# A change to a kernel

A Trainium2 kernel in Tile for eight cores. Each change is traced through the code before it is run; then its result is given, and at the end why.

## The inputs

From the reference program:

~~~python
kernel_name = 'mk_decoder_preln_d1_seqx_r4_e0352e'
~~~

The reference program's inputs, by name, type and shape, before any split over the cores:

~~~text
x: bfloat16 [4, 512, 256]
ctx_1024: bfloat16 [4, 1601, 256]
L0_attn_Wq: bfloat16 [256, 1024]
L0_attn_Wk: bfloat16 [256, 1024]
L0_attn_Wv: bfloat16 [256, 1024]
L0_attn_Wo: bfloat16 [1024, 256]
L0_attn_bo: bfloat16 [256]
L0_attn_rel_pos_bias: bfloat16 [16, 256]
L0_xattn_Wq: bfloat16 [256, 256]
L0_xattn_bq: bfloat16 [256]
L0_xattn_Wkv: bfloat16 [512, 256]
L0_xattn_bkv: bfloat16 [512]
L0_xattn_q_gamma: bfloat16 [16]
L0_xattn_k_gamma: bfloat16 [16]
L0_ffn_classifier_weight: bfloat16 [40, 256]
L0_ffn_e_score_correction_bias: bfloat16 [40]
L0_ffn_gate_up_proj: bfloat16 [40, 256, 256]
L0_ffn_down_proj: bfloat16 [32, 256, 128]
~~~

## The kernel

This version passes the check below.

~~~python
from concourse import mybir
import concourse.bass as bass
from contextlib import ExitStack
F = mybir.dt.float32
B = mybir.dt.bfloat16
I32 = mybir.dt.int32
AF = mybir.ActivationFunctionType
OP = mybir.AluOpType
AX = mybir.AxisListType.X
PSUM = bass.MemoryType.PSUM
DRAM = bass.MemoryType.DRAM
RMS_EPS = 1.1920928955078125e-07
def input_shard_spec():
    b = (("core_a", "core_b"), None, None)
    return {"x": b, "ctx_1024": b}
def kernel(tc, ins, outs):
    with ExitStack() as es:
        _body(tc, tc.nc, {k: v[:] for k, v in ins.items()}, outs, es)
def _body(tc, nc, ins, outs, es):
    def pool(name, bufs, stack=es, **k):
        return stack.enter_context(tc.tile_pool(name=name, bufs=bufs, **k))
    cst = pool("cst", 1)
    wk = pool("wk", 1)
    pt = pool("pt", 1)
    psX = {n: pool("ps" + n, 1, space=PSUM) for n in ("xa", "xb", "gA", "gB")}
    psW = pool("psW", 1, space=PSUM)
    psA = pool("psA", 1, space=PSUM)
    drm = pool("drm", 1, space=DRAM)
    early_es = ExitStack()
    ear = pool("ear", 1, stack=early_es)
    V, S, G, T = nc.vector, nc.scalar, nc.gpsimd, nc.tensor
    def ap(t, off, dims):
        a = t[:]
        return bass.AP(a.tensor, a.offset + off, dims)
    x = ins["x"][0]
    xnv = x.rearrange("(c k p) d -> c p k d", p=128, k=2)
    xov = x.rearrange("(c p two) d -> two p c d", p=128, two=2)
    xkt = [ear.tile([128, 2, 256], B, name=f"xkt{c}") for c in range(2)]
    xo = cst.tile([128, 2, 256], B, name="xo")
    rpb = ear.tile([16, 256], B, name="rpb")
    w3 = {n: ear.tile([128, 2, 1024], B, name="w" + n) for n in ("Wk", "Wq", "Wv")}
    ctxT = ear.tile([128, 2, 1664], B, name="ctxT")
    WkvT = ear.tile([128, 2, 512], B, name="WkvT")
    WqxT = cst.tile([128, 2, 256], B, name="WqxT")
    WcT = cst.tile([128, 2, 64], B, name="WcT")
    WcT2 = cst.tile([128, 2, 16], B, name="WcT2")
    WgT = [cst.tile([128, 2, 2048], B, name=f"WgT{i}") for i in range(4)]
    WdT = [cst.tile([128, 1, 2048], B, name=f"WdT{i}") for i in range(4)]
    ctx = ins["ctx_1024"][0]
    TR = nc.sync.dma_start_transpose
    E_ = mybir.EngineType
    es.enter_context(tc.manual_schedule(engines={E_.SP}))
    ms = ExitStack()
    ms.enter_context(tc.manual_schedule())
    S.preload_act_table_set("natural_log_exp_and_others")
    nc.sync.dma_start(out=rpb[:], in_=ins["L0_attn_rel_pos_bias"])
    nc.sync.dma_start(out=xkt[0][:], in_=xnv[0])
    nc.sync.dma_start(out=xkt[1][:], in_=xnv[1])
    def ldw(n):
        nc.sync.dma_start(out=w3[n][:], in_=ins["L0_attn_" + n].rearrange("(c p) n -> p c n", p=128))
    ldw("Wk")
    ldw("Wq")
    warm = cst.tile([128, 512], B, name="warm")
    V.memset(warm[:], 0.0)
    wps = psA.tile([128, 512], F, name="a")
    for _ in range(9):
        T.matmul(wps[:], lhsT=warm[:, 0:128], rhs=warm[:], start=True, stop=True)
    hg = nc.gpsimd.partition_id() % 2
    pm = ear.tile([128, 3, 64], B, name="pm")
    flip = ear.tile([128, 128], B, name="flip")
    ident = cst.tile([128, 128], B, name="ident")
    G.memset(pm[:], 0.0)
    for k, base in enumerate((-126, -127, -126)):
        G.affine_select(out=pm[:, k], in_=pm[:, k], compare_op=OP.not_equal, fill=1.0, base=base, pattern=[[2, 64]], channel_multiplier=1)
    G.tensor_copy(flip[:], pm[:].rearrange("p a b -> p (a b)")[:, bass.ds(hg * 64, 128)])
    def bcast(name, src, n, p=None):
        t = (p or cst).tile([128, n], B, name=name)
        G.dma_start(out=t[:], in_=src.partition_broadcast(128))
        return t
    E = ear.tile([16, 256], B, name="E")
    S.activation(E[:], rpb[:], AF.Exp, scale=1.0 / 64)
    TB0 = ear.tile([16, 384], B, name="TB0")
    TB1 = ear.tile([16, 386], B, name="TB1")
    ps_ = E[:].ap[0][0]
    V.memset(TB0[:, 0:128], 0.0)
    V.memset(TB1[:, 0:129], 0.0)
    V.tensor_copy(TB0[:, 128:256], ap(E, 255, [[ps_, 16], [-2, 128]]))
    V.tensor_copy(TB0[:, 256:384], E[:, 0:1].to_broadcast([16, 128]))
    V.tensor_copy(TB1[:, 129:257], ap(E, 254, [[ps_, 16], [-2, 128]]))
    V.tensor_copy(TB1[:, 257:386], E[:, 0:1].to_broadcast([16, 129]))
    tbl = drm.tile([16, 2, 384], B, name="tbl")
    G.dma_start(out=tbl[:, 0, :], in_=TB0[:])
    G.dma_start(out=tbl[:, 1, :], in_=TB1[:, bass.ds(hg, 384)])
    G.dma_start(out=w3["Wv"][:], in_=ins["L0_attn_Wv"].rearrange("(c p) n -> p c n", p=128))
    EBT = ear.tile([128, 16, 320], B, name="EBT")
    nc.sync.dma_start(out=EBT[0:64], in_=ap(tbl, 1, [[1, 64], [768, 16], [1, 320]]))
    nc.sync.dma_start(out=EBT[64:128], in_=ap(tbl, 384 + 1, [[1, 64], [768, 16], [1, 320]]))
    bkv = cst.tile([128, 512], B, name="bkv")
    G.memset(ident[:], 1.0)
    G.affine_select(out=ident[:], in_=ident[:], compare_op=OP.is_equal, fill=0.0, base=0, pattern=[[-1, 128]], channel_multiplier=1)
    TR(out=WkvT[:], in_=ins["L0_xattn_Wkv"])
    TR(out=ctxT[:, :, 0:512], in_=ctx[0:512, :])
    Wo = ear.tile([128, 8, 256], B, name="Wo")
    nc.sync.dma_start(out=Wo[:], in_=ins["L0_attn_Wo"].rearrange("(c p) n -> p c n", p=128))
    TR(out=ctxT[:, :, 512:1024], in_=ctx[512:1024, :])
    TR(out=WqxT[:], in_=ins["L0_xattn_Wq"])
    TR(out=ctxT[:, :, 1024:1600], in_=ctx[1024:1600, :])
    VV = ear.tile([128, 4, 16, 65], B, name="VV")
    G.memset(VV[:, :, :, 64:65], 1.0)
    kbs = [ear.tile([128, 2, 16, 32], B, name=f"kb{i}") for i in range(3)]
    KxT = cst.tile([128, 13, 4, 128], B, name="KxT")
    Vx = cst.tile([128, 13, 16, 17], B, name="Vx")
    qbs = [cst.tile([128, 16, 32], B, name=f"qb{c}") for c in range(2)]
    bkview = bkv[:].rearrange("p (a two) -> p two a", two=2)
    eps5 = cst.tile([128, 1], F, name="eps5")
    epsr = cst.tile([128, 1], F, name="epsr")
    V.memset(eps5[:], 1e-5)
    V.memset(epsr[:], RMS_EPS)
    okt = cst.tile([128, 34], F, name="okt")
    rsum = cst.tile([128, 2, 16], F, name="rsum")
    okb = cst.tile([128, 2], B, name="okb")
    every_ok = cst.tile([128, 8, 2], B, name="every_ok")
    def ok_inputs():
        G.memset(okt[:, 33:34], 1.0)
        am = cst.tile([128, 33], F, name="am")
        G.tensor_scalar(am[:, 0:16], nm_["gqk"][:], 4.375, None, OP.is_le)
        G.tensor_scalar(am[:, 16:32], nm_["gqk"][:], -4.375, None, OP.is_ge)
        nm_["am"] = am
    def ok_late():
        am = nm_["am"]
        V.tensor_reduce(okt[:, 32:33], am[:, 0:32], axis=AX, op=OP.min)
        V.tensor_reduce(am[0:16, 32:33], rpb[:], axis=AX, op=OP.max, apply_absolute_value=True)
        V.tensor_scalar(okt[0:16, 33:34], am[0:16, 32:33], 1280.0, None, OP.is_le)
    def ok_sums(c):
        o = okt[:, 16 * c:16 * c + 16]
        G.tensor_scalar(o, rsum[:, c], 1e-20, None, OP.is_ge)
        lo = wk.tile([128, 16], F, name="oklo")
        G.tensor_scalar(lo[:], rsum[:, c], 1e20, None, OP.is_le)
        G.tensor_tensor(o, o, lo[:], OP.mult)
    def ok_send():
        with nc.allow_low_precision(reason="zeros and ones"):
            V.tensor_reduce(okb[:, 0:1], okt[:], axis=AX, op=OP.min)
        V.tensor_copy(okb[:, 1:2], okb[:, 0:1])
        with tc.collective(replica_groups=[list(range(8))], shared_outs=[every_ok[:]], sems=1) as cc:
            (recv,) = cc.sems
            cc.remote_dma_broadcast_einops(every_ok[:], okb[:], remote_sem=recv, repeat="R p f -> S p R f")
            cc.wait_inc(recv, 16, acquire=[every_ok[:]])
    okc = cst.tile([128, 1], B, name="okc")
    def ok_min():
        V.tensor_reduce(okc[:], every_ok[:, :, 0], axis=AX, op=OP.min)
    def ok_flag():
        p = big(F, (1, 1), "gB")
        T.matmul(p[:], lhsT=okc[:], rhs=ones1[:], start=True, stop=True)
        flag = cst.tile([1, 1], I32, name="flag")
        V.tensor_scalar(flag[:], p[:], 127.5, None, OP.is_lt)
        nm_["flag"] = flag
    ones1 = cst.tile([128, 1], B, name="ones1")
    V.memset(ones1[:], 1.0)
    QB = [cst.tile([128, 4, 4, 128], B, name=f"QB{c}") for c in range(2)]
    QP = [cst.tile([128, 4, 128], B, name=f"QP{c}") for c in range(2)]
    nm_ = {}
    xbs = []
    def mems():
        for k in range(3):
            G.memset(kbs[k][:].bitcast(F), 0.0)
        G.dma_start(out=bkv[:], in_=ins["L0_xattn_bkv"].partition_broadcast(128))
        G.dma_start(out=xo[:], in_=xov[bass.ds(hg, 1), :, :, :].rearrange("o p c d -> (o p) c d"))
        bo = nm_["bo"] = bcast("bo", ins["L0_attn_bo"], 256)
        nm_["bqx"] = bcast("bqx", ins["L0_xattn_bq"], 256)
        gq = bcast("gq", ins["L0_xattn_q_gamma"], 16)
        gk = bcast("gk", ins["L0_xattn_k_gamma"], 16)
        for c in range(2):
            G.memset(qbs[c][:].bitcast(F), 0.0)
        for c in range(2):
            G.memset(QB[c][:].bitcast(F), 0.0)
        G.memset(Vx[:, :, :, 16:17], 1.0)
        with nc.allow_non_contiguous_dma(reason="one row"):
            G.dma_start(out=ctxT[:, :, 1600:1601], in_=ctx[1600:1601, :].rearrange("o (c p) -> p c o", p=128))
        nm_["esb"] = bcast("esb", ins["L0_ffn_e_score_correction_bias"], 40)
        for c in range(2):
            xb = cst.tile([128, 256], F, name=f"xb{c}")
            G.tensor_tensor(xb[:], xo[:, c, :], bo[:], OP.add)
            xbs.append(xb)
        gqk = nm_["gqk"] = cst.tile([128, 16], F, name="gqk")
        G.tensor_tensor(gqk[:], gq[:], gk[:], OP.mult)
        G.tensor_scalar(gqk[:], gqk[:], 0.25, None, OP.mult)
        ok_inputs()
    def rsqrt_act(out, var, n, scale, eps, np_=128):
        t = wk.tile([128, n], F, name=f"lnv{n}", bufs=2)
        S.activation(t[0:np_], var, AF.Ln, scale=scale, bias=eps[0:np_])
        S.activation(out, t[0:np_], AF.Exp, scale=-0.5)
    mhalf = cst.tile([128, 1], F, name="mhalf")
    V.memset(mhalf[:], -0.5)
    def rsqrt_pool(out, var, eps):
        t = wk.tile([128, 1], F, name="ve", bufs=2)
        G.tensor_scalar(t[:], var, eps, None, OP.add)
        G.tensor_tensor(out, t[:], mhalf[:], OP.pow)
    def ln_gen(srcs, dsts, act=True):
        n = len(srcs)
        mv = wk.tile([128, n, 2], F, name=f"mv{n}", bufs=2)
        rs = wk.tile([128, n], F, name=f"rs{n}", bufs=2)
        for i, s in enumerate(srcs):
            st = wk.tile([128, 6], F, name="bst", bufs=2)
            V.bn_stats(st[:], s)
            V.bn_aggr(mv[:, i, :], st[:])
        yield
        if act:
            rsqrt_act(rs[:], mv[:, :, 1], n, 1.0, eps5)
        else:
            rsqrt_pool(rs[:], mv[:, 0, 1:2], 1e-5)
        for i, (s, d) in enumerate(zip(srcs, dsts)):
            V.tensor_scalar(d, s, mv[:, i, 0:1], rs[:, i:i + 1], OP.subtract, OP.mult)
    def ln(srcs, dsts, act=True):
        for _ in ln_gen(srcs, dsts, act):
            pass
    xT = ear.tile([128, 2, 512], B, name="xT")
    KT = ear.tile([128, 8, 512], B, name="KT")
    QT = ear.tile([128, 8, 256], B, name="QT")
    x1 = [cst.tile([128, 256], F, name=f"x1_{c}") for c in range(2)]
    x2 = [cst.tile([128, 256], F, name=f"x2_{c}") for c in range(2)]
    xps = xT[:].ap[0][0]
    ebs = EBT[:].ap[0][0]
    rot = [0]
    def big(dtype=F, shape=(128, 1024), tag=None):
        if tag is None:
            tag = ("xa", "xb")[rot[0] % 2]
            rot[0] += 1
        if tag == "w":
            return psW.tile(list(shape), dtype, name="w")
        return psX[tag].tile(list(shape), dtype, name="s" + tag)
    grot = [0]
    def gtag():
        grot[0] += 1
        return ("gA", "gB")[grot[0] % 2]
    def ev2(dst, src):
        n = dst.shape[1] // 2
        V.tensor_copy(dst[:, 0:n], src[:, 0:n])
        S.copy(dst[:, n:], src[:, n:])
    def lnT(c):
        xn = [wk.tile([128, 256], B, name=f"xn{i}") for i in range(2)]
        ln([xkt[c][:, i, :] for i in range(2)], [t[:] for t in xn])
        p = psA.tile([128, 2, 256], B, name="a")
        for d in range(2):
            for i in range(2):
                T.transpose(p[:, d, i * 128:(i + 1) * 128], xn[i][:, d * 128:(d + 1) * 128], flip[:])
        V.tensor_copy(xT[:, :, c * 256:(c + 1) * 256], p[:])
    def kproj(c, j0, n, tag, cp):
        p = big(F, (128, n, 256), tag)
        for j in range(n):
            for d in range(2):
                T.matmul(p[:, j, :], lhsT=w3["Wk"][:, d, (j0 + j) * 128:(j0 + j + 1) * 128], rhs=xT[:, d, c * 256:(c + 1) * 256], start=d == 0, stop=d == 1)
        cp(KT[:, j0:j0 + n, c * 256:(c + 1) * 256], p[:])
    def qproj(c, j0, n, tag, cp):
        p = big(F, (128, n, 128), tag)
        for j in range(n):
            for d in range(2):
                rhs = ap(xT, d * 512 + c * 256 + 63, [[xps, 128], [128, 2], [-1, 64]])
                T.matmul(p[:, j, :], lhsT=w3["Wq"][:, d, (j0 + j) * 128:(j0 + j + 1) * 128], rhs=rhs, start=d == 0, stop=d == 1)
        cp(QT[:, j0:j0 + n, c * 128:(c + 1) * 128], p[:])
    def vproj(kt, j0, n, tag, cp):
        p = big(F, (128, n, 512), tag)
        for j in range(n):
            for d in range(2):
                T.matmul(p[:, j, :], lhsT=xT[:, d, kt * 128:(kt + 1) * 128], rhs=w3["Wv"][:, d, (j0 + j) * 512:(j0 + j + 1) * 512], start=d == 0, stop=d == 1)
        cp(VV[:, kt, 8 * j0:8 * (j0 + n), 0:64], p[:].rearrange("p t (a b) -> p (t a) b", b=64))
    def selfattn(c):
        nk = 2 * c + 2
        ppu = 2 // (c + 1)
        O = wk.tile([128, 16, 64], B, name="O", bufs=2)
        box = [None]
        def spv(u, P2):
            for j in range(ppu):
                for b in range(2):
                    hd = 2 * (u * ppu + j) + b
                    if c == 1 and hd % 4 == 0:
                        box[0] = psW.tile([128, 4, 65], F, name="w")
                    if c == 0 and hd % 4 == 0:
                        box[0] = (psA if c == 0 and hd % 8 == 4 else psW).tile([128, 4, 65], F, name="a" if c == 0 and hd % 8 == 4 else "w")
                    acc = box[0]
                    na = 4
                    for kr in range(nk):
                        T.matmul(acc[:, hd % na, :], lhsT=P2[:, b, j, kr, :], rhs=VV[:, nk - 1 - kr, hd, :], start=(hd % na == 0 and kr == 0), stop=(kr == nk - 1), skip_group_check=True)
                    if hd % na == na - 1:
                        r = rsum[:, c, hd - na + 1:hd + 1]
                        V.reciprocal(r, acc[:, :, 64])
                        V.tensor_tensor(O[:, hd - na + 1:hd + 1, :], acc[:, :, 0:64], r.unsqueeze(2).to_broadcast([128, na, 64]), OP.mult)
        P2s = {}
        def S_(u):
            if c == 0:
                s0 = big(F, (128, 2, ppu, nk, 128))
                sv = [s0[:, 0], s0[:, 1]]
            else:
                tt = [big(F, (128, ppu, nk, 128), t) for t in ("gA", "gB")]
                sv = [t[:] for t in tt]
            for j in range(ppu):
                hp = u * ppu + j
                for kr in range(nk):
                    kt = nk - 1 - kr
                    for b in range(2):
                        T.matmul(sv[b][:, j, kr, :], lhsT=KT[64 * b:64 * b + 64, hp, kt * 128:(kt + 1) * 128], rhs=QT[64 * b:64 * b + 64, hp, c * 128:(c + 1) * 128], start=True, stop=True)
            def later():
                P = pt.tile([128, 2, ppu, nk, 128], B, name="P", bufs=5)
                P2 = pt.tile([128, 2, ppu, nk, 128], B, name="P2", bufs=5)
                if c == 0:
                    S.activation(P[:], s0[:], AF.Exp, scale=1.0 / 64)
                for b in range(2):
                    if c:
                        S.activation(P[:, b], sv[b], AF.Exp, scale=1.0 / 64)
                    h0 = 2 * u * ppu + b
                    eb = ap(EBT, h0 * 320, [[ebs, 128], [640, ppu], [64, nk], [1, 128]])
                    V.tensor_tensor(P2[:, b], P[:, b], eb, OP.mult)
                P2s[u] = P2
            return later
        def PV_(u):
            spv(u, P2s.pop(u))
        def OT_():
            OT = wk.tile([128, 8, 128], B, name="OT")
            of = O[:].rearrange("p a b -> p (a b)")
            p = psW.tile([128, 8, 128], B, name="w")
            for i in range(8):
                T.transpose(p[:, i, :], of[:, i * 128:(i + 1) * 128], ident[:])
            V.tensor_copy(OT[:], p[:])
            box[0] = OT
        yb = [None]
        def Wo_(i0=0, i1=8):
            if i0 == 0:
                yb[0] = psW.tile([128, 256], F, name="w")
            y = yb[0]
            for i in range(i0, i1):
                T.matmul(y[:], lhsT=box[0][:, i, :], rhs=Wo[:, i, :], start=i == 0, stop=i == 7)
            if i1 < 8:
                return
            V.tensor_tensor(x1[c][:], y[:], xbs[c][:], OP.add)
            ok_sums(c)
        return S_, PV_, OT_, Wo_
    def ctxkv(k0, act, tags):
        n = 2 if k0 < 12 else 1
        m = 128 if k0 < 12 else 65
        kn = wk.tile([128, 2, 256], B, name="kn", bufs=3)
        sq = wk.tile([128, 2, 256], B, name="sq", bufs=2)
        ss = wk.tile([128, 32], F, name="ss", bufs=2)
        rr = wk.tile([128, 32], F, name="rr", bufs=2)
        def part(i):
            kt = k0 + i
            p = big(F, (128, 512), tags[i])
            for d in range(2):
                T.matmul(p[0:m, :], lhsT=ctxT[:, d, kt * 128:kt * 128 + m], rhs=WkvT[:, d, :], start=d == 0, stop=d == 1)
            pv = p[0:m].rearrange("p (a two) -> p two a", two=2)
            V.tensor_tensor(kn[0:m, i], pv[:, 0], bkview[0:m, 0], OP.add)
            (S.copy if act else V.tensor_copy)(Vx[0:m, kt, :, 0:16], pv[:, 1].rearrange("p (a b) -> p a b", b=16))
            if i < n - 1:
                return None
            if act:
                S.activation(sq[0:m, 0:n], kn[0:m, 0:n], AF.Square)
            else:
                G.tensor_tensor(sq[0:m, 0:n], kn[0:m, 0:n], kn[0:m, 0:n], OP.mult)
            V.tensor_reduce(ss[0:m, 0:n * 16], sq[0:m, 0:n].rearrange("p n (a b) -> p (n a) b", b=16), axis=AX, op=OP.add)
            kb = kbs[k0 // 2 % 3]
            def later():
                rsqrt_act(rr[0:m, 0:n * 16], ss[0:m, 0:n * 16], n * 16, 1.0 / 16, epsr, m)
                G.tensor_tensor(kb[0:m, 0:n, :, 0:16].rearrange("p n a b -> p (n a) b"), kn[0:m, 0:n].rearrange("p n (a b) -> p (n a) b", b=16), rr[0:m, 0:n * 16].unsqueeze(2).to_broadcast([m, n * 16, 16]), OP.mult)
                TR(out=KxT[:, k0:k0 + n].rearrange("p k g b -> p (k g) b"), in_=kb[:, 0:n].rearrange("p k a b -> p (k a b)"))
            return later
        return part
    def ctxnow(k0):
        f = ctxkv(k0, True, (gtag(), gtag()))
        f(0)
        f(1)()
    def qprep(c):
        xn = wk.tile([128, 256], B, name="xnq", bufs=2)
        yield from ln_gen([x1[c][:]], [xn[:]])
        yield
        p = psW.tile([128, 2, 128], B, name="w")
        for d in range(2):
            T.transpose(p[:, d, :], xn[:, d * 128:(d + 1) * 128], ident[:])
        xnT = wk.tile([128, 2, 128], B, name="xnT", bufs=2)
        V.tensor_copy(xnT[:], p[:])
        yield
        pq = psW.tile([128, 256], F, name="w")
        for d in range(2):
            T.matmul(pq[:], lhsT=xnT[:, d, :], rhs=WqxT[:, d, :], start=d == 0, stop=d == 1)
        q = wk.tile([128, 16, 16], F, name="q")
        V.tensor_tensor(q[:].rearrange("p a b -> p (a b)"), pq[:], nm_["bqx"][:], OP.add)
        sq = wk.tile([128, 16, 16], F, name="ox")
        V.tensor_tensor(sq[:], q[:], q[:], OP.mult)
        ss = wk.tile([128, 16], F, name="qss")
        V.tensor_reduce(ss[:], sq[:], axis=AX, op=OP.add)
        rr = wk.tile([128, 16], F, name="qrr")
        qg = wk.tile([128, 16, 16], F, name="qg")
        G.tensor_tensor(qg[:], q[:], nm_["gqk"][:].unsqueeze(1).to_broadcast([128, 16, 16]), OP.mult)
        yield
        rsqrt_act(rr[:], ss[:], 16, 1.0 / 16, epsr)
        V.tensor_tensor(qbs[c][:, :, 0:16], qg[:], rr[:].unsqueeze(2).to_broadcast([128, 16, 16]), OP.mult)
        yield
        qbf = qbs[c][:].rearrange("p a b -> p (a b)")
        pT = psW.tile([128, 4, 128], B, name="w")
        for d in range(4):
            T.transpose(pT[:, d, :], qbf[:, d * 128:(d + 1) * 128], ident[:])
        V.tensor_copy(QP[c][:], pT[:])
        for j in range(4):
            (V if c else G).tensor_copy(QB[c][32 * j:32 * j + 32, :, j, :], QP[c][32 * j:32 * j + 32])
        G.tensor_tensor(x1[c][:], x1[c][:], bkview[:, 1], OP.add)
        yield
    units = [(q, g) for q in range(3) for g in range(4)] + [(3, 0)]
    def scores(c, quad, g, hs, tiled=False):
        m = 65 if quad == 3 else 128
        ts = [big(F, (128, 2, 4, 128), ("xa", "xb")[h]) for h in hs]
        if tiled:
            for i in range(4):
                for h, t, j in [(h, t, j) for h, t in zip(hs, ts) for j in (2 * h, 2 * h + 1)]:
                    kt, gg = (12, i) if quad == 3 else (4 * quad + i, g)
                    T.matmul(t[0:m, j % 2, i, :], lhsT=KxT[32 * j:32 * j + 32, kt, gg, 0:m], rhs=QP[c][32 * j:32 * j + 32, gg, :], start=True, stop=True)
        else:
            for h, t in zip(hs, ts):
                for i in range(2):
                    kt, gg = (12, 2 * h + i) if quad == 3 else (4 * quad + 2 * h + i, g)
                    T.matmul(t[0:m, i], lhsT=KxT[:, kt, gg, 0:m], rhs=QB[c][:, gg], start=True, stop=True)
        return ts
    accs = [None, None]
    zt = {}
    def pv(c, quad, g, h, P, tiled=False):
        m = 65 if quad == 3 else 128
        if c == 1 and quad == 2 and g >= 2:
            if not zt:
                for k, tag in ((2, "w"), (3, "gB")):
                    zt[k] = big(F, (128, 4, 17), tag)
                    T.matmul(zt[k][:], lhsT=identf[:], rhs=sp[:, 4 * k - 8:4 * k - 4], start=True, stop=False, skip_group_check=True)
            for a in range(2):
                for b in range(4):
                    i, j = (b, 2 * h + a) if tiled else (2 * h + a, b)
                    T.matmul(zt[g][:, j, :], lhsT=P[0:m, a, b, :], rhs=Vx[0:m, 8 + i, 4 * g + j, :], start=False, stop=True, skip_group_check=True)
            return
        first = accs[c] is None
        if first:
            accs[c] = psA.tile([128, 16, 17], F, name="a")
        for a in range(2):
            for b in range(4):
                i, j = (b, 2 * h + a) if tiled else (2 * h + a, b)
                kt, gg = (12, i) if quad == 3 else (4 * quad + i, g)
                T.matmul(accs[c][:, 4 * gg + j, :], lhsT=P[0:m, a, b, :], rhs=Vx[0:m, kt, 4 * gg + j, :], start=first, stop=kt == 12 or c == 1 and kt == 11, skip_group_check=True)
                first = False
    def xfinish(c, h0=0, h1=16):
        acc = accs[c]
        n = h1 - h0
        if n == 4:
            g = h0 // 4
            tot = zt[g]
            r = wk.tile([128, 4], F, name="r4", bufs=2)
            V.reciprocal(r[:], tot[:, :, 16])
            yield
            o = wk.tile([128, 4, 16], F, name="ox4", bufs=2)
            V.tensor_tensor(o[:], tot[:, :, 0:16], r[:].unsqueeze(2).to_broadcast([128, 4, 16]), OP.mult)
            yield
            V.tensor_tensor(x2[1][:, 64 * g:64 * g + 64], o[:].rearrange("p a b -> p (a b)"), x1[1][:, 64 * g:64 * g + 64], OP.add)
            yield
            V.bn_stats(st4[:, g, :], x2[1][:, 64 * g:64 * g + 64])
            yield
            return
        if c == 1:
            V.tensor_copy(sp[:], acc[:, 8:16])
        r = wk.tile([128, 16], F, name="r16")
        V.reciprocal(r[:, 0:n], acc[:, h0:h1, 16])
        o = wk.tile([128, 16, 16], F, name="ox")
        V.tensor_tensor(o[:, 0:n], acc[:, h0:h1, 0:16], r[:, 0:n].unsqueeze(2).to_broadcast([128, n, 16]), OP.mult)
        V.tensor_tensor(x2[c][:, 16 * h0:16 * h1], o[:, 0:n].rearrange("p a b -> p (a b)"), x1[c][:, 16 * h0:16 * h1], OP.add)
        if c == 1:
            for k in range(h0 // 4, h1 // 4):
                V.bn_stats(st4[:, k, :], x2[1][:, 64 * k:64 * k + 64])
        yield
    sp = cst.tile([128, 8, 17], F, name="sp")
    identf = cst.tile([128, 128], F, name="identf")
    st4 = cst.tile([128, 4, 6], F, name="st4")
    def xloop(steps, wide, half):
        o1 = units[0:8] + units[12:13] + units[8:12]
        order = [(0, q, g) for q, g in units] + [(1, q, g) for q, g in o1]
        t = scores(*order[0], (0, 1), True)
        tl = True
        due = {}
        pend = None
        for n, (c, q, g) in enumerate(order):
            m = 65 if q == 3 else 128
            nt, ntl = [], n in wide or n in half
            for k in range(2):
                h = 2 * n + k
                P = pt.tile([128, 2, 4, 128], B, name="P", bufs=5)
                S.activation(P[0:m], t[k][0:m], AF.Exp)
                for f in due.pop(h, ()):
                    f()
                if n + 1 < len(order):
                    if n not in wide:
                        nt += scores(*order[n + 1], (k,), ntl)
                    elif k == 1:
                        nt += scores(*order[n + 1], (0, 1), True)
                if pend is not None:
                    pv(*pend)
                pend = (c, q, g, k, P, tl)
                if n in (12, 25) and k == 1:
                    pv(*pend)
                    pend = None
                    if c == 0:
                        run(xfinish(0))
                    else:
                        fb = xfinish(1, 12, 16)
                        for f in (fb, fa, fb, fa, fb, fb):
                            next(f, None)
                if n == 24 and k == 0:
                    run(xfinish(1, 0, 8))
                if n == 25 and k == 0:
                    fa = xfinish(1, 8, 12)
                    run(fa, 2)
                for f in steps.get(h, ()):
                    r = f()
                    if r is not None:
                        due.setdefault(h + r[0], []).append(r[1])
            t, tl = nt, ntl
        for h in sorted(due):
            for f in due[h]:
                f()
    late = {}
    def router(c):
        st = late[c]
        xn, xnT = st["xn"], st["xnT"]
        pl = psW.tile([128, 40], F, name="w")
        for d in range(2):
            T.matmul(pl[:], lhsT=xnT[:, d, :], rhs=WcT[:, d, 0:40], start=d == 0, stop=d == 1)
        yield
        nm = wk.tile([128, 1], F, name="nm")
        V.tensor_reduce(nm[:], pl[:], axis=AX, op=OP.max, negate=True)
        yield
        e = wk.tile([128, 40], F, name="e")
        sm = wk.tile([128, 1], F, name="sm")
        S.activation(e[:], pl[:], AF.Exp, bias=nm[:], accum_out=sm[:])
        r1 = wk.tile([128, 1], F, name="r1")
        V.reciprocal(r1[:], sm[:])
        sel = wk.tile([128, 40], F, name="sel")
        V.scalar_tensor_tensor(sel[:], e[:], r1[:], nm_["esb"][:], op0=OP.mult, op1=OP.add)
        m8 = wk.tile([128, 8], F, name="m8")
        V.max(m8[:], sel[:])
        w = wk.tile([128, 40], F, name="w")
        V.scalar_tensor_tensor(w[:], sel[:], m8[:, 5:6], e[:], op0=OP.is_ge, op1=OP.mult)
        wb = st["wb"]
        V.tensor_scalar(wb[:, 0:32], w[:, 0:32], r1[:], 2.5 if c else 1.25, OP.mult, OP.mult)
        yield
        pw = psW.tile([128, 128], B, name="w")
        T.transpose(pw[:], wb[:], ident[:])
        wT = wk.tile([32, 128], B, name="wT")
        V.tensor_copy(wT[:], pw[0:32])
        wd = drm.tile([32, 128], B, name=f"wd{c}")
        nc.sync.dma_start(out=wd[:], in_=wT[:])
        wbc = st["wbc"]
        for i in range(4):
            nc.sync.dma_start(out=wbc[:, 8 * i:8 * i + 8, :], in_=wd[8 * i:8 * i + 8, :].rearrange("a b -> (a b)").partition_broadcast(128))
        zs = wk.tile([128, 1], F, name="zs")
        V.tensor_reduce(zs[:], w[:, 32:40], axis=AX, op=OP.add)
        V.tensor_scalar(zs[:], zs[:], r1[:], 2.5, OP.mult, OP.mult)
        V.scalar_tensor_tensor(st["xz"][:], xn[:], zs[:], x2[c][:], op0=OP.mult, op1=OP.add)
        yield
    def moe_front(c):
        st = late[c]
        xn, xnT = st["xn"], st["xnT"]
        if c == 0:
            ln([x2[c][:]], [xn[:]], act=False)
        else:
            mv = wk.tile([128, 2], F, name="mvl")
            rs = wk.tile([128, 1], F, name="rsl")
            V.bn_aggr(mv[:], st4[:])
            rsqrt_act(rs[:], mv[:, 1:2], 1, 1.0, eps5)
            V.tensor_scalar(xn[:], x2[c][:], mv[:, 0:1], rs[:], OP.subtract, OP.mult)
        yield
        p = psW.tile([128, 2, 128], B, name="w")
        for d in range(2):
            T.transpose(p[:, d, :], xn[:, d * 128:(d + 1) * 128], ident[:])
        V.tensor_copy(xnT[:], p[:])
        yield
    def moe_gu(c, e0, n, tag):
        st = late[c]
        xnT, t2a = st["xnT"], st["t2"]
        gu_ = big(F, (128, 2, n, 128), tag)
        if c == 0 and e0 % 4 == 0:
            T.matmul(gu_[:], lhsT=warm[:, 0:128], rhs=warm[:], start=True, stop=True)
        for j in range(n):
            ex = e0 + j
            wt = WgT[ex // 8]
            for k in range(2):
                for d in range(2):
                    o0 = (ex % 8) * 256 + k * 128
                    T.matmul(gu_[:, k, j, :], lhsT=wt[:, d, o0:o0 + 128], rhs=xnT[:, d, :], start=d == 0, stop=d == 1, skip_group_check=True)
        def later():
            th = wk.tile([128, n, 128], B, name=f"th{n}", bufs=2)
            t2v = t2a[:, e0:e0 + n, :]
            if c:
                S.activation(th[:], gu_[:, 0], AF.Silu)
                u = gu_[:, 1]
                if n == 4 and e0 < 24:
                    ub = wk.tile([128, n, 128], B, name=f"ub{n}", bufs=2)
                    S.copy(ub[:], gu_[:, 1])
                    u = ub[:]
                V.tensor_tensor(t2v, th[:], u, OP.mult)
                return
            t1 = wk.tile([128, n, 128], B, name=f"t1{n}", bufs=2)
            S.activation(th[:], gu_[:, 0], AF.Tanh, scale=0.5)
            V.scalar_tensor_tensor(t1[:], th[:], 1.0, gu_[:, 0], op0=OP.add, op1=OP.mult)
            V.tensor_tensor(t2v, t1[:], gu_[:, 1], OP.mult)
        return later
    def moe_t3(c, g):
        st = late[c]
        V.tensor_tensor(st["t2"][:, 8 * g:8 * g + 8, :], st["t2"][:, 8 * g:8 * g + 8, :], st["wbc"][:, 8 * g:8 * g + 8, :], OP.mult)
    def moe_y(c, e0, e1):
        st = late[c]
        if e0 == 0:
            st["y"] = psA.tile([128, 256], F, name="a") if c else big(F, (128, 256), "gA")
        y = st["y"]
        for ex in range(e0, e1):
            T.matmul(y[:], lhsT=st["t2"][:, ex, :], rhs=WdT[ex // 8][:, 0, ex % 8 * 256:(ex % 8 + 1) * 256], start=ex == 0, stop=ex == 31)
    def moe_fin(c):
        V.tensor_tensor(late[c]["fin"][:], late[c]["y"][:], late[c]["xz"][:], OP.add)
    def gather(c):
        ev = late[c]["every"]
        with tc.collective(replica_groups=[list(range(8))], shared_outs=[ev[:]], sems=1) as cc:
            (recv,) = cc.sems
            cc.remote_dma_broadcast_einops(ev[:], late[c]["fin"][:], remote_sem=recv, repeat="R p f -> S p R f")
            cc.wait_inc(recv, 16, acquire=[ev[:]])
    def put(c):
        oap = outs[0][:]
        dst = bass.AP(oap.tensor, oap.offset + c * 128 * 512, [[512, 128], [131072, 4], [1, 512]])
        nc.sync.dma_start(out=dst, in_=late[c]["every"][:].rearrange("p (b t) d -> p b (t d)", t=2))
    def run(gen, n=None):
        k = 0
        for _ in gen:
            k += 1
            if n is not None and k >= n:
                return False
        return True
    def chain(*gs):
        for g in gs:
            yield from g
    def drive(main, bg, per):
        for _ in main:
            for _ in range(per):
                next(bg, None)
    lnT(0)
    ms.close()
    mems()
    kproj(0, 0, 4, "xa", ev2)
    kproj(0, 4, 4, "xb", ev2)
    qproj(0, 0, 4, "gA", V.tensor_copy)
    qproj(0, 4, 4, "gB", S.copy)
    lnT(1)
    S_, PV_, OT_, Wo_ = selfattn(0)
    S_(0)()
    S_(1)()
    vproj(0, 0, 1, "gA", V.tensor_copy)
    vproj(0, 1, 1, "gB", S.copy)
    vproj(1, 0, 1, "gA", V.tensor_copy)
    vproj(1, 1, 1, "gB", S.copy)
    PV_(0)
    S_(2)()
    PV_(1)
    S_(3)()
    PV_(2)
    PV_(3)
    OT_()
    Wo_()
    run(qprep(0))
    ctxnow(0)
    ctxnow(2)
    for k in range(4):
        kproj(1, 2 * k, 2, gtag(), S.copy)
    qproj(1, 0, 4, gtag(), S.copy)
    qproj(1, 4, 4, gtag(), S.copy)
    ctxnow(4)
    for k in range(4):
        vproj(2 + k // 2, k % 2, 1, gtag(), V.tensor_copy if k % 2 else S.copy)
    ctxnow(6)
    S1, PV1, OT1, Wo1 = selfattn(1)
    es.enter_context(tc.manual_schedule())
    def moeload():
        gu = ins["L0_ffn_gate_up_proj"]
        dn = ins["L0_ffn_down_proj"]
        TR(out=WcT[:, :, 0:32], in_=ins["L0_ffn_classifier_weight"][0:32, :])
        TR(out=WcT2[:], in_=ins["L0_ffn_classifier_weight"][24:40, :])
        for i in range(4):
            TR(out=WgT[i][:], in_=gu[8 * i:8 * i + 8].rearrange("e i h -> (e i) h"))
        for i in range(4):
            TR(out=WdT[i][:], in_=dn[8 * i:8 * i + 8].rearrange("e h i -> (e h) i"))
        G.tensor_copy(WcT[:, :, 32:40], WcT2[:, :, 8:16])
    steps = {}
    def at(h, *fs):
        steps.setdefault(h, []).extend(fs)
    def adv(g, tag=None):
        return lambda: (next(g, None), tag)[1]
    qp1 = qprep(1)
    def s1(u):
        return (1, S1(u))
    def kvp(f, i):
        r = f(i)
        return None if r is None else (4, r)
    c8, c10, c12 = ctxkv(8, False, ("w", "w")), ctxkv(10, False, ("w", "w")), ctxkv(12, False, ("gA",))
    for k in range(4):
        at(k, lambda k=k: kvp((c8, c10)[k // 2], k % 2))
    for k in range(8):
        at(k, lambda k=k: s1(k))
        at((4, 5, 6, 7, 8, 8, 9, 9)[k], lambda k=k: PV1(k))
    at(8, lambda: kvp(c12, 0))
    at(15, moeload)
    at(11, OT1)
    at(12, lambda: Wo1(0, 4))
    at(13, lambda: Wo1(4, 8))
    for h in (13, 16, 17, 18, 21, 23):
        at(h, adv(qp1))
    def heat(k, tag="gA"):
        p = big(F, (128, 512), tag)
        for _ in range(k):
            T.matmul(p[:], lhsT=warm[:, 0:128], rhs=warm[:], start=True, stop=True)
    for h in (23, 24, 25, 26):
        at(h, lambda: heat(1))
    def openlate():
        early_es.close()
        openlat("lat", lat_es)
    lat_es = ExitStack()
    def openlat(pn, stack):
        lat = pool(pn, 1, stack=stack, reuse_waits="tile")
        for c in range(2):
            late[c] = dict(
                xn=lat.tile([128, 256], B, name=f"lxn{c}"), xnT=lat.tile([128, 2, 128], B, name=f"lxnT{c}"),
                t2=lat.tile([128, 32, 128], B, name=f"lt2{c}"), wbc=lat.tile([128, 32, 128], B, name=f"lwbc{c}"),
                wb=lat.tile([128, 128], B, name=f"lwb{c}"), xz=lat.tile([128, 256], F, name=f"lxz{c}"),
                fin=lat.tile([128, 256], B, name=f"lfin{c}"), every=lat.tile([128, 8, 256], B, name=f"lev{c}"))
            G.memset(late[c]["wb"][:], 0.0)
    at(25, openlate)
    g0 = {}
    def open0():
        g0.update(f=moe_front(0), r=router(0))
    at(26, open0)
    nx = lambda k: (lambda: (next(g0[k], None), None)[1])
    at(27, nx("f"))
    at(28, nx("f"))
    at(29, nx("r"))
    at(30, nx("r"))
    tags = ["gA", "gB"] * 3 + ["w", "gA", "gB"] * 4
    for k in range(16):
        at(29 + k // 2 * 2, lambda k=k: (2, moe_gu(0, 2 * k, 2, tags[k])))
    at(25, lambda: S.preload_act_table_set("exp_and_others") and None)
    at(31, nx("r"))
    at(33, nx("r"))
    for g in range(4):
        at(40 + 2 * g, lambda g=g: moe_t3(0, g))
    at(14, ok_late)
    at(14, lambda: V.tensor_copy(identf[:], ident[:]) and None)
    at(41, ok_send)
    at(46, ok_min)
    at(47, ok_flag)
    ys = [2, 2, 2, 2, 2, 0, 0, 0]
    for k in range(8):
        at(44 + k, lambda k=k: moe_y(0, sum(ys[:k]), sum(ys[:k + 1])))
    xloop(steps, {0, 12} | set(range(16, 22)), {4, 5, 6, 22, 23, 24})
    S.preload_act_table_set("natural_log_exp_and_others")
    fr, ro = moe_front(1), router(1)
    next(fr)
    moe_y(0, sum(ys), 28)
    next(fr)
    moe_y(0, 28, 32)
    next(ro)
    plan = [("xa", 4), ("xb", 4), ("gA", 2), ("gB", 2)] * 2 + [("xa", 4), ("xb", 4)]
    pend, e0 = [], 0
    for k, (tag, n) in enumerate(plan):
        pend.append(moe_gu(1, e0, n, tag))
        e0 += n
        if k in (0, 1):
            next(ro)
        if k == 1:
            run(ro)
            moe_fin(0)
            gather(0)
            put(0)
        if k >= 2:
            pend.pop(0)()
    for g in range(2):
        moe_t3(1, g)
        moe_y(1, 8 * g, 8 * g + 8)
    for f in pend:
        f()
    for g in range(2, 4):
        moe_t3(1, g)
        moe_y(1, 8 * g, 8 * g + 8)
    moe_fin(1)
    gather(1)
    put(1)
    def slow_attn(st):
        se = pool("slow", 1, stack=st)
        xk = se.tile([128, 4, 256], B, name="xk")
        nc.sync.dma_start(out=xk[:], in_=x.rearrange("(t p) d -> p t d", p=128))
        ws = {}
        for n in ("Wq", "Wk", "Wv"):
            ws[n] = se.tile([128, 2, 1024], B, name="s" + n)
            nc.sync.dma_start(out=ws[n][:], in_=ins["L0_attn_" + n].rearrange("(c p) n -> p c n", p=128))
        wo = se.tile([128, 8, 256], B, name="sWo")
        nc.sync.dma_start(out=wo[:], in_=ins["L0_attn_Wo"].rearrange("(c p) n -> p c n", p=128))
        rb = se.tile([16, 256], B, name="rb")
        nc.sync.dma_start(out=rb[:], in_=ins["L0_attn_rel_pos_bias"])
        ta = se.tile([16, 1026], B, name="ta")
        V.memset(ta[:, 0:513], -3e38)
        V.tensor_copy(ta[:, 513:769], ap(rb, 255, [[rb[:].ap[0][0], 16], [-1, 256]]))
        V.tensor_copy(ta[:, 769:1026], rb[:, 0:1].to_broadcast([16, 257]))
        tb = se.tile([16, 1024], B, name="tb")
        G.tensor_copy(tb[:], ta[:, bass.ds(nc.gpsimd.partition_id() % 2 + 1, 1024)])
        td = drm.tile([16, 1024], B, name="td")
        nc.sync.dma_start(out=td[:], in_=tb[:])
        xkn = se.tile([128, 4, 256], B, name="xkn")
        xon = se.tile([128, 2, 256], B, name="xon")
        for i in range(2):
            ln([xk[:, 2 * i + t, :] for t in range(2)], [xkn[:, 2 * i + t, :] for t in range(2)])
        ln([xo[:, t, :] for t in range(2)], [xon[:, t, :] for t in range(2)])
        xkT = se.tile([128, 2, 512], B, name="xkT")
        xoT = se.tile([128, 2, 256], B, name="xoT")
        for src, dst, n in ((xkn, xkT, 4), (xon, xoT, 2)):
            p = psA.tile([128, 2, n * 128], B, name="a")
            for d in range(2):
                for t in range(n):
                    T.transpose(p[:, d, t * 128:(t + 1) * 128], src[:, t, d * 128:(d + 1) * 128], ident[:])
            w = n * 128
            if n == 4:
                dst = bass.AP(dst[:].tensor, dst[:].offset + w - 1, [dst[:].ap[0], [w, 2], [-1, w]])
            else:
                dst = dst[:]
            V.tensor_copy(dst, p[:])
        k_, q_, v_ = (se.tile([128, a, b], B, name=n) for a, b, n in ((8, 512, "sk"), (8, 256, "sq"), (4, 1024, "sv")))
        for i in range(8):
            for wn, rhs, dst in (("Wk", xkT, k_[:, i, :]), ("Wq", xoT, q_[:, i, :])):
                p = big(F, (128, dst.shape[1]), gtag())
                for d in range(2):
                    T.matmul(p[:], lhsT=ws[wn][:, d, i * 128:(i + 1) * 128], rhs=rhs[:, d, :], start=d == 0, stop=d == 1)
                V.tensor_copy(dst, p[:])
            t, b = i // 2, i % 2
            p = big(F, (128, 512), gtag())
            for d in range(2):
                T.matmul(p[:], lhsT=xkT[:, d, t * 128:(t + 1) * 128], rhs=ws["Wv"][:, d, b * 512:(b + 1) * 512], start=d == 0, stop=d == 1)
            S.copy(v_[:, t, b * 512:(b + 1) * 512], p[:])
        so = se.tile([128, 16, 64], B, name="so")
        bia = se.tile([128, 512], B, name="bia")
        sb = se.tile([128, 512], F, name="sb")
        ex = se.tile([128, 512], B, name="ex")
        exT = se.tile([128, 4, 128], B, name="exT")
        nm = se.tile([128, 1], F, name="snm")
        mm = se.tile([128, 2], F, name="smm")
        sm = se.tile([128, 1], F, name="ssm")
        ot = se.tile([128, 8, 128], B, name="sot")
        xe = se.tile([128, 1601], B, name="xe")
        xeT = se.tile([128, 13, 128], B, name="xeT")
        ox = se.tile([128, 16, 16], F, name="sox")
        for c in range(2):
            for h in range(16):
                nc.sync.dma_start(out=bia[:], in_=ap(td, h * 1024 + 1 + 256 * c, [[2, 128], [1, 512]]))
                b = 64 * (h % 2)
                p = big(F, (128, 512), gtag())
                T.matmul(p[:], lhsT=q_[b:b + 64, h // 2, c * 128:(c + 1) * 128], rhs=k_[b:b + 64, h // 2, :], start=True, stop=True)
                V.tensor_tensor(sb[:], p[:], bia[:], OP.add)
                V.tensor_reduce(nm[:], sb[:], axis=AX, op=OP.max, negate=True)
                V.tensor_scalar(nm[:], nm[:], 1.0 / 64, None, OP.mult)
                S.activation(ex[:], sb[:], AF.Exp, scale=1.0 / 64, bias=nm[:], accum_out=sm[:])
                V.reciprocal(sm[:], sm[:])
                pT = psW.tile([128, 4, 128], B, name="w")
                for t in range(4):
                    T.transpose(pT[:, t, :], ex[:, t * 128:(t + 1) * 128], ident[:])
                V.tensor_copy(exT[:], pT[:])
                po = psA.tile([128, 64], F, name="a")
                for t in range(4):
                    T.matmul(po[:], lhsT=exT[:, t, :], rhs=v_[:, t, h * 64:(h + 1) * 64], start=t == 0, stop=t == 3)
                V.tensor_scalar(so[:, h, :], po[:], sm[:], None, OP.mult)
            of = so[:].rearrange("p a b -> p (a b)")
            pT = psW.tile([128, 8, 128], B, name="w")
            for t in range(8):
                T.transpose(pT[:, t, :], of[:, t * 128:(t + 1) * 128], ident[:])
            V.tensor_copy(ot[:], pT[:])
            y = psW.tile([128, 256], F, name="w")
            for t in range(8):
                T.matmul(y[:], lhsT=ot[:, t, :], rhs=wo[:, t, :], start=t == 0, stop=t == 7)
            V.tensor_tensor(x1[c][:], y[:], xbs[c][:], OP.add)
            run(qprep(c))
            for h in range(16):
                g, j = h // 4, h % 4
                pp = [big(F, (128, 8, 128), t) for t in ("xa", "xb")]
                for kt in range(13):
                    m = 128 if kt < 12 else 65
                    T.matmul(pp[kt // 8][:, kt % 8, 0:m], lhsT=QP[c][32 * j:32 * j + 32, g, :], rhs=KxT[32 * j:32 * j + 32, kt, g, 0:m], start=True, stop=True)
                pf = [t[:].rearrange("p a b -> p (a b)") for t in pp]
                V.tensor_reduce(mm[:, 0:1], pf[0], axis=AX, op=OP.max)
                V.tensor_reduce(mm[:, 1:2], pf[1][:, 0:577], axis=AX, op=OP.max)
                V.tensor_reduce(nm[:], mm[:], axis=AX, op=OP.max, negate=True)
                S.activation(xe[:, 0:1024], pf[0], AF.Exp, bias=nm[:])
                S.activation(xe[:, 1024:1601], pf[1][:, 0:577], AF.Exp, bias=nm[:])
                for k0, n in ((0, 8), (8, 5)):
                    pT = psW.tile([128, 8, 128], B, name="w")
                    for i in range(n):
                        m = 128 if k0 + i < 12 else 65
                        T.transpose(pT[0:m, i, :], xe[:, (k0 + i) * 128:(k0 + i) * 128 + m], ident[:])
                    nf = min(n, 12 - k0)
                    V.tensor_copy(xeT[:, k0:k0 + nf], pT[:, 0:nf])
                    if nf < n:
                        V.tensor_copy(xeT[0:65, 12], pT[0:65, nf])
                po = psA.tile([128, 17], F, name="a")
                for kt in range(13):
                    m = 128 if kt < 12 else 65
                    T.matmul(po[:], lhsT=xeT[0:m, kt, :], rhs=Vx[0:m, kt, h, :], start=kt == 0, stop=kt == 12)
                V.reciprocal(sm[:], po[:, 16:17])
                V.tensor_scalar(ox[:, h, :], po[:, 0:16], sm[:], None, OP.mult)
            V.tensor_tensor(x2[c][:], ox[:].rearrange("p a b -> p (a b)"), x1[c][:], OP.add)
            if c == 1:
                for k in range(4):
                    V.bn_stats(st4[:, k, :], x2[1][:, 64 * k:64 * k + 64])
    def slow_moe(st):
        openlat("lats", st)
        for c in range(2):
            run(moe_front(c))
            run(router(c))
            for e in range(0, 32, 2):
                moe_gu(c, e, 2, gtag())()
            for g in range(4):
                moe_t3(c, g)
                moe_y(c, 8 * g, 8 * g + 8)
            moe_fin(c)
            gather(c)
            put(c)
    fl = nc.values_load(nm_["flag"][0:1, 0:1], min_val=0, max_val=1, skip_runtime_bounds_check_because="result of a comparison")
    lat_es.close()
    with tc.If(fl > 0, preferred_fallthrough_block=False):
        for f in (slow_attn, slow_moe):
            with ExitStack() as st:
                f(st)
~~~

## The check

Each version is built for the chip and then run in the instruction-level simulator with its race detector on. The run must end, and the outputs must be finite and agree with the reference within bounds. A version can fail by a data race, a semaphore race, a deadlock, NaN or inf, wrong values, a read of memory that it has not written, or a refusal by the build. The simulator fills memory that was never written with NaN and refuses most reads of bytes that still belong to an earlier tile. Tile gives a tile its slot at its first write; tiles of one tag take their slots in the order in which the code first writes them, while other ready work may be reordered; a deadlock over slots is found when the kernel is built.

## Change 1, to the kernel above

~~~diff
--- before.py
+++ after.py
@@ -153,7 +153,7 @@
         T.matmul(p[:], lhsT=okc[:], rhs=ones1[:], start=True, stop=True)
         flag = cst.tile([1, 1], I32, name="flag")
         V.tensor_scalar(flag[:], p[:], 127.5, None, OP.is_lt)
-        nm_["flag"] = flag
+        return flag
     ones1 = cst.tile([128, 1], B, name="ones1")
     V.memset(ones1[:], 1.0)
     QB = [cst.tile([128, 4, 4, 128], B, name=f"QB{c}") for c in range(2)]
@@ -749,7 +749,6 @@
     at(14, lambda: V.tensor_copy(identf[:], ident[:]) and None)
     at(41, ok_send)
     at(46, ok_min)
-    at(47, ok_flag)
     ys = [2, 2, 2, 2, 2, 0, 0, 0]
     for k in range(8):
         at(44 + k, lambda k=k: moe_y(0, sum(ys[:k]), sum(ys[:k + 1])))
@@ -758,6 +757,7 @@
     fr, ro = moe_front(1), router(1)
     next(fr)
     moe_y(0, sum(ys), 28)
+    flag = ok_flag()
     next(fr)
     moe_y(0, 28, 32)
     next(ro)
@@ -768,10 +768,11 @@
         e0 += n
         if k in (0, 1):
             next(ro)
+        if k == 0:
+            moe_fin(0)
+            gather(0)
         if k == 1:
             run(ro)
-            moe_fin(0)
-            gather(0)
             put(0)
         if k >= 2:
             pend.pop(0)()
@@ -921,7 +922,7 @@
             moe_fin(c)
             gather(c)
             put(c)
-    fl = nc.values_load(nm_["flag"][0:1, 0:1], min_val=0, max_val=1, skip_runtime_bounds_check_because="result of a comparison")
+    fl = nc.values_load(flag[0:1, 0:1], min_val=0, max_val=1, skip_runtime_bounds_check_because="result of a comparison")
     lat_es.close()
     with tc.If(fl > 0, preferred_fallthrough_block=False):
         for f in (slow_attn, slow_moe):
~~~

### Trace

1. Hunks in order.
 - `ok_flag` now returns `flag` instead of storing it in `nm_`. It touches PSUM tag `gB`, `okc`, `ones1` and the `cst` tile `flag` ([1,1] int32).
 - `at(47, ok_flag)` is removed, so that TensorE matmul and VectorE compare leave half-step 47.
 - `flag = ok_flag()` is added after `moe_y(0, sum(ys), 28)`, between the two `next(fr)` calls.
 - `moe_fin(0)` and `gather(0)` move from plan trip k=1 (after `run(ro)`) to trip k=0; `put(0)` stays at k=1. They touch the `gA` accumulator, `fin`, `xz`, `every` and the collective's semaphore.
 - `values_load` reads the Python name `flag`.

2. Names. Does `flag` exist at its new read? `flag = ok_flag()` runs once in `_body`, before `fl = nc.values_load(flag[0:1, 0:1], ...)`. Inside `ok_flag` the same name is a separate local. The printed text has no other reader of `nm_["flag"]`. The tile comes from `cst`, which stays open to the end under its own name, so nothing recycles it.

3. Producers of the flag. `ok_min` at 46 writes `okc` from `every_ok`, filled by `ok_send` at 41 with `cc.wait_inc(recv, 16, acquire=[every_ok[:]])`. The last half-step is 2*25+1 = 51, so 41 and 46 both run inside `xloop`, and the flag matmul comes later. `ones1` is set at the top. All inputs are written before the read.

4. Who holds `gB` (one slot) around the old and new places? For chunk 0, `tags` has six gA/gB entries, then `w, gA, gB`. For k=15, index 9 past the six, the tag is `w`; k=14 is `gB`, issued at 43 with its `later` due at 45. Previously the flag tile followed at 47.

 `zt[3]` also takes `gB`: it opens when `pv` first sees c=1, quad 2, g=2. `order` places that unit at n = 13+8+1+2 = 24, so its first delayed `pv` is at h=49. The flag used to precede `zt[3]`; now it follows it.

5. Is `zt[3]` finished when the flag matmul writes the bank? At n=25, k=1, `pv(*pend)` is the last accumulation, then `for f in (fb, fa, fb, fa, fb, fb)` advances `fb` four times: reciprocal, multiply, add, `bn_stats`. The two reads of `tot` are the first two. All are issued before `xloop` returns. The new `gB` tile therefore has only completed accessors to wait for, none issued after it: no slot cycle. The flag's start=True clears has_written bits over bank × quadrant, as the Trainium skill's PSUM page describes, but no group in that bank is still open.

6. Next `gB` user: plan trip k=3, `("gB", 2)`. The flag's sole PSUM reader, `V.tensor_scalar(flag[:], p[:], 127.5, ...)`, is issued before it. That later group's matmuls carry their own start flags. VectorE reads PSUM and writes int32 SBUF, legal as before.

7. `gA` across the change. `moe_y(0, ...)` opened `y` in `gA` at 44; `ys` sums to 10, then 10–28 and 28–32 follow, and ex=31 carries stop. The flag matmul between them uses another bank, so the accumulation is not disturbed. `moe_fin(0)` at k=0 is issued after the stop matmul and before k=2's `gA` tile. Moving it earlier shortens the hold.

8. Other inputs to `moe_fin(0)`: `xz` for chunk 0 is written in `router(0)`. `nx("r")` fires at 29, 30, 31 and 33; the fourth advance runs the transpose, DMAs and the `xz` write. The data exist well before k=0. `router(1)` writes only `late[1]` and shared `wk` scratch, none read by `moe_fin(0)`.

9. Could the earlier gather hang? At k=0, `next(ro)` has issued `nm`; `e`, `wb` and the SP DMAs for `wd1`/`wbc` come afterwards. The engine that carries `wait_inc` is not printed. Whichever it is, each core's send depends only on its own `fin` and the readiness of peers, while `router(1)` feeds no send of gather 0. A wait can delay the router tail but not close a cycle.

10. Semaphores and transposes. The collective order stays ok, gather 0, gather 1, each with its own `sems=1` context and acquire. Remote traffic beside crossbar transposes is a hang hazard per the Trainium skill's hang page; `moeload` issues the last fast-path transposes at 15, feeding weights already consumed by chunk 0, through `WgT[3]` and `WdT[3]`. No new overlap appears.

11. `put(0)` still follows gather 0 and reads `every` acquired by `wait_inc`; chunk 0's `every` has no other fast-path writer.

12. Weighing: no fault was reached. The riskiest new access is the flag matmul into `gB` after `zt[3]`, closed by the four `next(fb)` calls before `xloop` ends. The earlier collective is next, closed by its independence from `router(1)`. Forecast: the version should pass.

Verdict before the run: it passes the check (chance of passing: 91 in 100).

### Result

The version passed the check.

## Why change 1 passed

A near version deadlocked:

~~~text
concourse.bass_interp.DeadlockException: Deadlock detected!
Tile sgB_2067 (needed by I-2068, InstMatmult from kernel.py::153) is waiting for a slot of tag 'sgB' (without tag= or offset=, a tile's tag is its name) of pool 'psgB' (bufs=1); all of that tag's slots are held by sgB_2048.
If the tiles on a line above must be live at the same time, raise bufs= for their tag or give some of them another tag.
Core 0, ins I-2070, InstTensorScalarPtr from kernel.py::155 deadlocked waiting for instruction I-2068, InstMatmult from kernel.py::153 to complete in instruction I-2070
[cut]
~~~

From that version to this one:

~~~diff
--- before.py
+++ after.py
@@ -154,5 +154,5 @@
         flag = cst.tile([1, 1], I32, name="flag")
         V.tensor_scalar(flag[:], p[:], 127.5, None, OP.is_lt)
-        nm_["flag"] = flag
+        return flag
     ones1 = cst.tile([128, 1], B, name="ones1")
     V.memset(ones1[:], 1.0)
@@ -748,7 +748,6 @@
     at(14, ok_late)
     at(14, lambda: V.tensor_copy(identf[:], ident[:]) and None)
-    at(36, ok_send)
-    at(42, ok_min)
-    at(43, ok_flag)
+    at(41, ok_send)
+    at(46, ok_min)
     ys = [2, 2, 2, 2, 2, 0, 0, 0]
     for k in range(8):
@@ -759,4 +758,5 @@
     next(fr)
     moe_y(0, sum(ys), 28)
+    flag = ok_flag()
     next(fr)
     moe_y(0, 28, 32)
@@ -769,8 +769,9 @@
         if k in (0, 1):
             next(ro)
+        if k == 0:
+            moe_fin(0)
+            gather(0)
         if k == 1:
             run(ro)
-            moe_fin(0)
-            gather(0)
             put(0)
         if k >= 2:
@@ -922,5 +923,5 @@
             gather(c)
             put(c)
-    fl = nc.values_load(nm_["flag"][0:1, 0:1], min_val=0, max_val=1, skip_runtime_bounds_check_because="result of a comparison")
+    fl = nc.values_load(flag[0:1, 0:1], min_val=0, max_val=1, skip_runtime_bounds_check_because="result of a comparison")
     lat_es.close()
     with tc.If(fl > 0, preferred_fallthrough_block=False):
~~~

The easiest break is tag `gB`: pool `psgB` has one slot, so the flag matmul in `ok_flag` needs every reader of the previous `gB` tile to be able to finish first. Here `flag = ok_flag()` stands after `xloop`. The previous tile is `zt[3]`. Its reciprocal and multiply are issued inside `xloop` by `for f in (fb, fa, fb, fa, fb, fb)`, ahead of the flag's compare on VectorE. The next `gB` user, plan trip k=3, comes later.

The near version had `at(43, ok_flag)`. At 43 `moe_gu` for k=14 first fills `gB`, and its reads wait in `later`, due at 45. The flag matmul I-2068 then needs the slot held by sgB_2048, which is that k=14 tile: no other `gB` tile is opened between it and the flag's, and its nine matmuls, the k=15 tile and that tile's eight matmuls account for the numbers 2049 to 2066. The compare I-2070 waits for I-2068 and stands on VectorE ahead of the `later` reads that would free the slot, which closes a cycle. The rule comes from the message (bufs=1, slot held) and the code's order. The kernel before the change was protected by 47, after the reads at 45 and before `zt[3]` opens at 49.

The wait in the moved `gather(0)` holds no engine: by default `wait_inc` only declares a count, and `put(0)`, which reads `every`, still follows `run(ro)`.

The trace in hindsight. The forecast was right. Step 5 decided it, with step 4's schedule: 45 for the k=14 reads, 49 for `zt[3]`, and four advances of `fb` all recount correctly.

Step 9 is false in "A wait can delay the router tail": `wait_inc` executes nothing by default; later accesses to `every` wait, and the router tail makes none. That step guessed around an unprinted engine; its conclusion stands without the guess.

Step 8 is false in "`router(1)` writes only `late[1]` and shared `wk` scratch": it also writes `psW` tiles and the DRAM tile `wd1`. `moe_fin(0)` reads neither.

The pass settles the `gB` order and the earlier gather for the simulator. Step 10's chip hazard was not run on a chip.

To carry over. When a call that takes a one-slot PSUM tag moves, find the tag's previous tile and check that its deferred readers are issued before the new tile's own reader on the same engine.
